# A change to a kernel

A Trainium2 kernel in raw Bass for eight cores. Each change is traced through the code before it is run; then its result is given, and at the end why.

## The inputs

From the reference program:

~~~python
kernel_name = 'mk_decoder_preln_d1_seqx_r4_27d2e2'
~~~

The reference program's inputs, by name, type and shape, before any split over the cores:

~~~text
x: float32 [16, 256, 256]
ctx_1024: float32 [16, 256, 256]
mask_1x1xSxS2_ik0: int32 [1, 1, 256, 256]
L0_attn_Wq: float32 [256, 256]
L0_attn_Wk: float32 [256, 256]
L0_attn_Wv: float32 [256, 256]
L0_xattn_wq: float32 [256, 256]
L0_xattn_wk: float32 [256, 256]
L0_xattn_wv: float32 [256, 256]
L0_xattn_wo: float32 [256, 256]
L0_ffn_w1: float32 [8, 256, 128]
L0_ffn_b1: float32 [8, 128]
L0_ffn_w2: float32 [8, 128, 256]
L0_ffn_b2: float32 [8, 256]
L0_ffn_centroids: float32 [8, 256]
L0_ffn_w_route: float32 [8, 256]
~~~

## The kernel

This version passes the check below. Parts that the changes do not touch are left out, as marked.

~~~python
from contextlib import ExitStack
import concourse.bass as bass
from concourse import mybir
ALU = mybir.AluOpType
ACT = mybir.ActivationFunctionType
AX_X = mybir.AxisListType.X
F32 = mybir.dt.float32
F32R = mybir.dt.float32r
BF16 = mybir.dt.bfloat16
I32 = mybir.dt.int32
NCORES = 8
BATCHES = 16
NB = BATCHES // NCORES
P = 128
S = 256
T = S // P
D = 256
C = D // P
H = 16
DK = D // H
HC = P // DK
E = 8
DE = 128
EPS = 1e-5
MASKED = -float(2 ** 32)
LOWEST = -3.0e38
INV_SQRT_D = 1.0 / 16.0
INV_SQRT_DK = 0.25
NORM_MAX = 1e12
QROWS = 3 * DK
MROWS = QROWS + 1
STACK_AT = (0, P - MROWS)
STACK_END = (P - MROWS, P)
VW = 2 * DK
GROUP = 4
NGROUPS = NB * H // GROUP
NPROBS = 8
GROWS = 96
HEADS = NB * H
LAG = 8
PV_LAG = 2
STEPS = HEADS + LAG + PV_LAG
WARM = {"warm0": 21, "warm1": 2, "warm2": 1, "warm3": 3}
RAMP_WARM = [0, 2, 2, 2, 2, 2, 2, 2, 1, 2, 1, 1]
BEFORE = [("warm0", 0), ("wqk", 0), ("xT", 0), ("selfY", 0), ("warm1", 0), ("selfS", 0), ("selfV", 0), ("selfPT", 0),
          ("xT", 1), ("warm2", 0), ("selfO", 0), ("keys", 0), ("keys", 1), ("selfY", 1), ("alive", 0), ("x2T", 0),
          ("queries", 0), ("second_queries", 0), ("maskT", 0), ("selfS", 1), ("selfV", 1), ("values", 0), ("warm3", 0),
          ("selfPT", 1)]
BEFORE_BANK = {("wqk", 0): 0, ("xT", 0): 1, ("selfY", 0): 2, ("selfS", 0): 3, ("selfV", 0): 4, ("selfPT", 0): 6,
               ("xT", 1): 5, ("selfO", 0): 0, ("keys", 0): 1, ("keys", 1): 2, ("selfY", 1): 3, ("alive", 0): 4,
               ("x2T", 0): 5, ("queries", 0): 0, ("second_queries", 0): 6, ("maskT", 0): 4, ("selfS", 1): 3,
               ("selfV", 1): 5, ("values", 0): 4, ("selfPT", 1): 6}
DURING = {1: [("selfO", 1)], 2: [("values", 1)], 5: [("x2T", 1)], 7: [("queries", 1)],
          27: [("natural0", 0), ("natural1", 0)], 28: [("attT", 0)], 31: [("wo", 0)], 36: [("x3T", 0)],
          37: [("logits", 0)], 39: [("logitsT", 0)]}
MAX_STEP = {GROUP * g + GROUP: g for g in range(NGROUPS)}
PV_STEP = {GROUP * g + GROUP - 1 + LAG + PV_LAG: g for g in range(NGROUPS)}
AHEAD = {40: 1, 41: 1}
AFTER = [("hidden0", 0), ("hidden1", 0), ("natural0", 1), ("natural1", 1), ("hidden2", 0), ("gatesT", 0),
         ("rest2", 0), ("attT", 1), ("gate0", 0), ("gate1", 0), ("hidden3", 0), ("wo", 1), ("rest3", 0),
         ("gate2", 0), ("gate3", 0), ("sum0", 0), ("x3T", 1), ("sum1", 0), ("logits", 1), ("hidden0", 1),
         ("logitsT", 1), ("hidden1", 1), ("sum2", 0), ("hidden2", 1), ("gatesT", 1), ("rest2", 1), ("hidden3", 1),
         ("gate0", 1), ("gate1", 1), ("rest3", 1), ("gate2", 1), ("gate3", 1), ("sum0", 1), ("sum1", 1), ("sum2", 1)]
HALVED = {(f"hidden{name[4]}", b) for name, b in AFTER if name.startswith("rest")}
SUMS = [(e, part) for pair in range(E // 2) for part in range(2) for e in (2 * pair, 2 * pair + 1)]
SUMMED = {"sum0": SUMS[:9], "sum1": SUMS[9:12], "sum2": SUMS[12:]}
FREED = ("gate2", 1)
NBANKS = 7
CROSS_BANKS = (4, 5, 6)
def place_work():
    bank, turn, uses = {}, {}, [0] * NBANKS
    def put(item, k):
        bank[item] = k
        uses[k] += 1
        turn[item] = uses[k]
    for item in BEFORE:
        if item[0] not in WARM:
            put(item, BEFORE_BANK[item])
    before = list(uses)
    n = 0
    for step in range(STEPS):
        if step in MAX_STEP:
            put(("max", MAX_STEP[step]), CROSS_BANKS[n % len(CROSS_BANKS)])
            n += 1
        for item in DURING.get(step, []):
            put(item, CROSS_BANKS[n % len(CROSS_BANKS)])
            n += 1
# ... lines 88 to 97 left out
BANK, TURN, USES_BEFORE = place_work()
SPLIT = ("xT", "selfY", "selfV", "selfPT", "x2T", "attT", "x3T")
FIRST_QUERIES = ("queries", "second_queries")
WV_SELF, WQ, WK, WV, WO = range(5)
PAIRS = [i ^ HC for i in range(32)]
def wait(engine, semaphore, value):
    if value > 0:
        engine.wait_ge(semaphore, value)
def decoder_layer(nc, x, ctxT_in, mask, Wq, Wk, weights, w1, b1, w2, b2, cent, routes,
                  c_ident, c_onehot, c_cos, c_sin, out):
    with ExitStack() as stack:
        def sb(name, shape, dt=F32):
            return stack.enter_context(nc.sbuf_tensor(name, shape, dt))
        def parts(name, shape):
            return sb(name + "_hi", shape, F32R), sb(name + "_lo", shape, F32R)
        def bank(name):
            return stack.enter_context(nc.psum_tensor(name, [P, 2, 256], F32))
        def sem(name):
            return stack.enter_context(nc.semaphore(name))
# ... lines 117 to 119 left out
        work_ps = scores_ps + scoresT_ps + [bank(f"work{k}_ps") for k in range(len(CROSS_BANKS))]
        ident = sb("ident", [P, P])
        ident_b = sb("ident_b", [P, P], BF16)
        cos_k = sb("cos_k", [P, S])
# ... lines 124 to 172 left out
        kstack = sb("kstack", [P, H, S], F32R)
        qstack = sb("qstack", [P, NB, H, S], F32R)
        vals = [sb(f"vals{b}", [P, T, H, VW]) for b in range(NB)]
        maxima = sb("maxima", [P, NB, T, H])
        mrow = sb("mrow", [GROUP, 2, S], F32R)
        probs = sb("probs", [P, NPROBS, T, S])
        att = sb("att", [P, GROUP, S])
        att_rec = sb("att_rec", [P, NB, T, H])
        logits_s = sb("logits_s", [P, NB, S])
# ... lines 182 to 190 left out
        gatesT = [sb(f"gatesT{b}", [GROWS, S], F32R) for b in range(NB)]
        w2s = [qstack[:, 0, 8 * k:8 * k + 8, :] for k in range(2)]
        gated = [[t[:, 8 * k:8 * k + 8, :] for k in range(2)] for t in (kstack[:], qstack[:, 1])]
        hidden = [probs[:, 4 * b:4 * b + 4].rearrange("p a t s -> p (a t) s") for b in range(NB)]
# ... lines 195 to 244 left out
        k_paired, k_mixed, k_summed, k_rounded, k_split = (
            [sem(f"k{b}_{step}") for b in range(NB)] for step in ("paired", "mixed", "summed", "rounded", "split"))
        q_shuffled = sem("q_shuffled")
        q_turned = sem("q_turned")
# ... lines 249 to 254 left out
        k_stacked = [sem(f"k_stacked{b}{c}") for b in range(NB) for c in range(C)]
        q_stacked = [sem(f"q_stacked{b}{c}") for b in range(NB) for c in range(C)]
        scores_ready = sem("scores_ready")
        max_found = sem("max_found")
        mrow_loaded = [sem("mrow_even_loaded"), sem("mrow_odd_loaded")]
        scoresT_ready = sem("scoresT_ready")
        probs_ready = sem("probs_ready")
# ... lines 262 to 275 left out
        def W(name, b):
            return work_ps[BANK[name, b]]
        def begin(pe, name, b):
            wait(pe, work_copied[BANK[name, b]], TURN[name, b] - 1)
        def ready(engine, name, b):
            engine.wait_ge(work_ready[BANK[name, b]], TURN[name, b])
        def copied(engine, name, b):
            engine.wait_ge(work_copied[BANK[name, b]], TURN[name, b])
        def taken(ins, name, b):
            ins.then_inc(work_copied[BANK[name, b]], 1)
        def experts_parts(i):
            return [(t[:, i] if i < 2 else u[:, 4 * (i - 2):4 * (i - 1)]).rearrange("p a b -> p (a b)")
                    for t, u in zip(w1s, w2s)]
        first_mixed = probs[:, 0].rearrange("p t s -> p (t s)")
        def keys_raw(c):
            return rope[c][:, 1].bitcast(F32), rope[c][:, 0].bitcast(F32)
        def queries_parts(b):
            if b == 0:
                places = [probs[:, k].rearrange("p t s -> p (t s)") for k in range(2)]
                return [place.bitcast(F32R) for place in places], (places[1], places[0])
            places = [rope[0][:, k] for k in range(2)]
            return places, (places[1].bitcast(F32), places[0].bitcast(F32))
        block = stack.enter_context(nc.Block())
        @block.sync
        def _(sp):
            outv = out.rearrange("b (t p) d -> p b t d", p=P)
            xv = x.rearrange("b (t p) d -> p b t d", p=P)
            def load_weight(i):
                sp.dma_start(raw_weight[i], weights[i]).then_inc(weight_loaded[i], 16)
            sp.dma_start(xr[:, 0], xv[:, 0]).then_inc(x_loaded[0], 16)
            sp.dma_start(raw_qk[0], Wq.rearrange("(c p) d -> p c d", p=P)).then_inc(raw_loaded[0], 16)
            sp.dma_start(ident[:], c_ident).then_inc(loaded["ident"], 16)
            load_weight(WV_SELF)
            sp.dma_start(xr[:, 1], xv[:, 1]).then_inc(x_loaded[1], 16)
            load_weight(WK)
            for c in range(C):
                sp.dma_start(raw_ctx[:, c], ctxT_in[c]).then_inc(ctx_loaded[c], 16)
            sp.dma_start(raw_mask, mask.rearrange("a b (t p) k -> p (a b t) k", p=P)).then_inc(loaded["mask"], 16)
            sp.dma_start(cos_k[:], c_cos).then_inc(loaded["cos"], 16)
            sp.dma_start(sin_k[:], c_sin).then_inc(loaded["sin"], 16)
            load_weight(WQ)
            load_weight(WV)
            sp.dma_start(cent_s[:], cent).then_inc(loaded["cent"], 16)
            sp.wait_ge(minus_set, 1)
            sp.wait_ge(stacks_zeroed, 1)
            for b in range(NB):
                row = STACK_AT[b] + QROWS
                sp.dma_start(kstack[row:row + 1].bitcast(F32), minus[:].bitcast(F32)).then_inc(loaded["minus"], 16)
            sp.dma_start(raw_routes[:], routes).then_inc(loaded["routes"], 16)
            sp.dma_start(b1T[:], b1).then_inc(loaded["b1"], 16)
            load_weight(WO)
            sp.wait_ge(b2_zeroed, 1)
            for r in range(3):
                sp.dma_start(b2raw[32 * r:32 * r + E], b2).then_inc(b2_loaded, 16)
            def load_experts(i):
                wait(sp, experts_split, i)
                dst = raw_experts[:].rearrange("p (e j) -> p e j", e=E if i < 2 else E // 2)
                src = w1[:, i] if i < 2 else w2[:, 4 * (i - 2):4 * (i - 1)]
                sp.dma_start(dst, src).then_inc(experts_loaded[i], 16)
            load_experts(0)
            sp.dma_start(raw_onehot, c_onehot.rearrange("r (e p) -> r e p", e=E)).then_inc(loaded["onehot"], 16)
            def stack_part(j, b, c, r, src, semaphore):
                rows_ = slice(STACK_AT[b] + r, STACK_AT[b] + QROWS, 3)
                stack_ = kstack[rows_, HC * c:HC * c + HC] if j == 0 else qstack[rows_, b, HC * c:HC * c + HC]
                sp.dma_start(stack_.bitcast(F32), src.bitcast(F32)).then_inc(semaphore, 16)
            def stack_keys(b, c):
                for part, places, made in ((0, (0, 2), k_rounded), (1, (1,), k_split)):
                    sp.wait_ge(made[b], c + 1)
                    for r in places:
                        stack_part(0, b, c, r, rope[c][:, part, b * S:(b + 1) * S], k_stacked[C * b + c])
            def stack_queries(b, c):
                sp.wait_ge(stacks_zeroed, 2 + 2 * b + c)
                for part, places, made in ((0, (0, 1), q_rounded), (1, (2,), q_split)):
                    sp.wait_ge(made, C * b + c + 1)
                    for r in places:
                        stack_part(1, b, c, r, queries_parts(b)[0][part][:, c * S:(c + 1) * S], q_stacked[C * b + c])
            def send_maxima(g):
                b, h = divmod(GROUP * g, H)
                copied(sp, "max", g)
                sp.dma_start(qstack[STACK_AT[b] + QROWS:STACK_AT[b] + MROWS, b, h:h + GROUP].bitcast(F32),
                             mrow[:, g % 2].bitcast(F32)).then_inc(mrow_loaded[g % 2], 16)
            for c in range(C):
                stack_keys(0, c)
                stack_queries(0, c)
            for c in range(C):
                stack_keys(1, c)
            for g in range(NGROUPS):
                send_maxima(g)
                if g in (1, 3):
                    stack_queries(1, g // 2)
                if g in (2, 5, 7):
                    load_experts(1 + (2, 5, 7).index(g))
            for b in range(NB):
                for t in range(T):
                    copied(sp, f"out{t}", b)
                    sp.dma_start(outv[:, b, t], xr[:, b, t]).then_inc(stored, 16)
            sp.wait_ge(stored, 16 * NB * T)
        @block.gpsimd
        def _(pool):
            g = nc.gpsimd
            for t, value in ((half_c, 0.5), (three_c, 3.0), (sixteenth_c, 1.0 / 16.0), (power_c, -0.5),
                             (logit_scale, 1.0)):
                g.memset(t[:], value).then_inc(small_set, 1)
            pool.wait_ge(small_set, 5)
            g.memset(b2raw[:], 0.0).then_inc(b2_zeroed, 1)
            g.memset(minus[:].bitcast(F32), -1.0).then_inc(minus_set, 1)
            g.memset(kstack[:].bitcast(F32), 0.0).then_inc(stacks_zeroed, 1)
            def zero_queries(b, c):
                g.memset(qstack[:, b, HC * c:HC * c + HC].bitcast(F32), 0.0).then_inc(stacks_zeroed, 1)
            def root(l, b):
                n = NB * l + b
                pool.wait_ge(ln_var, n + 1)
                g.tensor_tensor(rs0[:, n, 0:2], var[:, n, 0:2], power_c[:, 0:2], ALU.pow).then_inc(ln_power, 1)
# ... lines 389 to 392 left out
                def then(ins):
                    done[0] += 1
                    ins.then_inc(cosn_ready, 1)
                    pool.wait_ge(cosn_ready, done[0])
# ... lines 397 to 406 left out
            def mask_bits():
                pool.wait_ge(loaded["mask"], 16)
                g.tensor_scalar(maskN[:], raw_mask, 0.0, MASKED, ALU.is_equal, ALU.mult).then_inc(mask_made, 1)
            def low_part(dst, src, hi):
                return g.tensor_tensor(dst, src, hi.bitcast(F32), ALU.subtract)
            def split_weight(i, nth):
                pool.wait_ge(weights_rounded, nth)
                low_part(wT[1][:, i], raw_weight[i], wT[0][:, i]).then_inc(weights_split[i], 1)
            def split_context(c):
                pool.wait_ge(ctx_rounded, c + 1)
                low_part(ctxT[1][:, c], raw_ctx[:, c], ctxT[0][:, c]).then_inc(ctx_split, 1)
            def mix_keys(b, c):
                pool.wait_ge(k_paired[b], c + 1)
                pool.wait_ge(loaded["sin"], 16)
                pairs = keys_raw(c)[1][:, b * S:(b + 1) * S]
                g.tensor_tensor(pairs, pairs, sin_k[:], ALU.mult).then_inc(k_mixed[b], 1)
            def sum_keys(b, c):
                turned, pairs = (t[:, b * S:(b + 1) * S] for t in keys_raw(c))
                pool.wait_ge(k_mixed[b], c + 1)
                if b == 0:
                    pool.wait_ge(k_turned, c + 1)
                else:
                    copied(pool, "keys", c)
                g.tensor_tensor(turned, turned, pairs, ALU.add).then_inc(k_summed[b], 1)
            def split_keys(b, c):
                k = slice(b * S, (b + 1) * S)
                pool.wait_ge(k_rounded[b], c + 1)
                low_part(rope[c][:, 1, k], keys_raw(c)[0][:, k], rope[c][:, 0, k]).then_inc(k_split[b], 1)
            def turn_queries(b):
                (hi, lo), (turned, pairs) = queries_parts(b)
                copied(pool, "alive", 0)
                for c in range(C):
# ... lines 439 to 442 left out
                    if c == C - 1:
                        copied(pool, "queries", b)
                    else:
                        pool.wait_ge(q_turned_first, 1)
                    g.tensor_tensor(turned[:, k], turned[:, k], pairs[:, k], ALU.add).then_inc(q_summed, 1)
                    pool.wait_ge(q_rounded, C * b + c + 1)
                    low_part(lo[:, k], turned[:, k], hi[:, k]).then_inc(q_split, 1)
            def split_experts(i):
                pool.wait_ge(experts_rounded, i + 1)
                hi, lo = experts_parts(i)
                low_part(lo, raw_experts[:], hi).then_inc(experts_split, 1)
            def low_gated(b, i):
                pool.wait_ge(gated_rounded, 4 * b + i + 1)
                k = slice(2 * i, 2 * i + 2)
                low_part(gated[b][1][:, k], hidden[b][:, k], gated[b][0][:, k]).then_inc(gated_split[b][i], 1)
            def centroid_norms():
                v = cent_n[:, 1:2]
                pool.wait_ge(cent_square, 2)
                g.tensor_tensor(cent_n[:, 2:3], v, power_c[0:E, 0:1], ALU.pow).then_inc(cent_newton, 1)
                pool.wait_ge(cent_newton, 1)
                g.tensor_tensor(cent_n[:, 3:4], cent_n[:, 2:3], cent_n[:, 2:3], ALU.mult).then_inc(cent_newton, 1)
                pool.wait_ge(cent_newton, 2)
                g.tensor_tensor(cent_n[:, 4:5], cent_n[:, 3:4], v, ALU.mult).then_inc(cent_newton, 1)
                pool.wait_ge(cent_newton, 3)
                g.tensor_scalar(cent_n[:, 5:6], cent_n[:, 4:5], -0.5, 1.5, ALU.mult, ALU.add).then_inc(cent_newton, 1)
                pool.wait_ge(cent_newton, 4)
                g.tensor_tensor(logit_scale[0:E], cent_n[:, 5:6], cent_n[:, 2:3], ALU.mult).then_inc(cent_newton, 1)
            root(0, 0)
            pool.wait_ge(loaded["ident"], 16)
            g.tensor_copy(ident_b[:], ident[:]).then_inc(ident_rounded, 1)
            pool.wait_ge(xn_ready[0], 1)
            zero_queries(0, 0)
# ... lines 475 to 526 left out
        def _(act):
# ... lines 528 to 530 left out
            def round_weight(i):
                act.wait_ge(weight_loaded[i], 16)
                a.copy(wT[0][:, i], raw_weight[i]).then_inc(weights_rounded, 1)
            def round_context(c):
                act.wait_ge(ctx_loaded[c], 16)
                a.copy(ctxT[0][:, c], raw_ctx[:, c]).then_inc(ctx_rounded, 1)
            def round_experts(i):
                act.wait_ge(experts_loaded[i], 16)
                a.copy(experts_parts(i)[0], raw_experts[:]).then_inc(experts_rounded, 1)
            def round_out(name, b):
                ready(act, name, b)
                hi, lo = parts_of[name][b]
                a.copy(hi[:], W(name, b)[:]).then_inc(rounded[name], 1)
            def round_keys(b, c):
                k = slice(b * S, (b + 1) * S)
                act.wait_ge(k_summed[b], c + 1)
                a.copy(rope[c][:, 0, k], keys_raw(c)[0][:, k]).then_inc(k_rounded[b], 1)
            def centre(l, b):
                n = NB * l + b
                act.wait_ge(ln_var, n + 1)
                for t in range(T):
                    last = a.activation(rows[b][:, t], xr[:, b, t], ACT.Identity, bias=neg_mean[:, n, t:t + 1])
                last.then_inc(ln_centred, 1)
            def scale_rows(l, b):
                n = NB * l + b
                act.wait_ge(ln_centred, l + 1)
                act.wait_ge(ln_newton, 3 * n + 3)
                for t in range(T):
                    last = a.activation(rows[b][:, t], rows[b][:, t], ACT.Copy, scale=rstd[:, n, t:t + 1])
                last.then_inc(xn_ready[b], 1)
            def round_queries(b, c):
                act.wait_ge(q_summed, C * b + c + 1)
                k = slice(c * S, (c + 1) * S)
                (hi, lo), (turned, pairs) = queries_parts(b)
                a.copy(hi[:, k], W(FIRST_QUERIES[c], 0)[:, 0] if b == 0 else turned[:, k]).then_inc(q_rounded, 1)
            def copy_values(b):
                ready(act, "values", b)
                act.wait_ge(vals_set, b + 1)
                taken(a.copy(vals[b][:, :, :, 0:DK], W("values", b)[:].rearrange("p t (h d) -> p t h d", h=H)),
                      "values", b)
            def spread_alive():
                act.wait_ge(mask_made, 2)
                for t in range(T):
                    a.activation(alive_b[:, t], dead[:, t:t + 1].to_broadcast([P, P]), ACT.Copy, bias=1.0,
                                 scale=1.0 / MASKED).then_inc(alive_spread, 1)
            def make_mask():
                act.wait_ge(mask_made, 2)
                for t in range(T):
                    a.activation(maskN[:, t], maskN[:, t], ACT.Identity, bias=dead[:, t:t + 1]).then_inc(
                        mask_ready, 1)
            def copy_mask():
                ready(act, "maskT", 0)
                taken(a.copy(maskT[:], W("maskT", 0)[:]), "maskT", 0)
            def self_softmax(b):
                act.wait_ge(self_bias_ready, b + 1)
                for t in range(T):
                    last = a.activation(rows[b][:, t], W("selfS", b)[:, t], ACT.Exp, bias=self_bias[:, b, t:t + 1],
                                        accum_out=self_sum[:, b, t:t + 1])
                taken(last, "selfS", b)
            def softmax(i):
                act.wait_ge(scoresT_ready, i + 1)
                if i == 0:
                    for w in weights_split:
                        act.wait_ge(w, 1)
                wait(act, pv_done, (i - NPROBS) // GROUP + 1)
                a.activation(probs[:, i % NPROBS], scoresT_ps[i % 2][:], ACT.Exp, scale=INV_SQRT_DK).then_inc(
                    probs_ready, 1)
            def round_maxima(g):
                ready(act, "max", g)
                wait(act, mrow_loaded[g % 2], 16 * (g // 2))
                taken(a.copy(mrow[:, g % 2], W("max", g)[0:GROUP, 0, :]), "max", g)
            def copy_attention(k):
                act.wait_ge(pv_done, 2 * k + 2)
                half = k % 2
                if half == 0 and k:
                    copied(act, "natural1", 0)
                a.copy(att[:, 2 * half:2 * half + 2, :], pv_ps[:]).then_inc(att_copied, 1)
            def scaled_logits(b):
                ready(act, "logits", b)
                act.wait_ge(vals_set, 4)
                act.wait_ge(cent_newton, 5)
                taken(a.activation(logits_s[0:2 * E, b], W("logits", b)[0:2 * E, 0, :], ACT.Copy,
                                   scale=logit_scale[:]), "logits", b)
            def gate_exponentials(b):
                act.wait_ge(gate_shift, b + 1)
                a.activation(expd[:, b], shifted[:, b], ACT.Exp).then_inc(gate_exp, 1)
            def gates_out(b):
                ready(act, "gatesT", b)
                a.copy(gatesT[b][:], W("gatesT", b)[0:GROWS, 0, :]).then_inc(gatesT_rounded, 1)
            def expert_rows(b, i):
                name = f"hidden{i}"
                ready(act, name, b)
                for k in range(2):
                    e = 2 * i + k
                    last = a.activation(hidden[b][:, e], W(name, b)[:, k], ACT.Gelu, bias=b1T[:, e:e + 1])
                taken(last, name, b)
            def round_gated(b, i):
                copied(act, f"gate{i}", b)
                a.copy(gated[b][0][:, 2 * i:2 * i + 2], hidden[b][:, 2 * i:2 * i + 2]).then_inc(gated_rounded, 1)
            act.wait_ge(work_ready[BANK["wqk", 0]], TURN["wqk", 0])
            a.activation(wqk[0][:], W("wqk", 0)[:], ACT.Copy, scale=INV_SQRT_D).then_inc(wqk_rounded, 1)
# ... lines 632 to 660 left out
            round_weight(WO)
            act.wait_ge(loaded["routes"], 16)
            a.copy(cwT[0][:], raw_routes[:]).then_inc(routes_rounded, 1)
            def round_constants():
                act.wait_ge(b2_loaded, 48)
                a.copy(b2s[:], b2raw[:]).then_inc(b2_rounded, 1)
                act.wait_ge(loaded["b1"], 16)
                act.wait_ge(loaded["onehot"], 16)
                a.copy(onehot[:], raw_onehot).then_inc(onehot_rounded, 1)
            round_constants()
            centre(1, 1)
            during = {2: [lambda: copy_values(1)], 3: [lambda: scale_rows(1, 1)], 5: [lambda: round_out("x2T", 1)],
                      6: [lambda: round_experts(0)],
                      8: [lambda: round_queries(1, 0)], 11: [lambda: round_queries(1, 1)],
                      20: [lambda: round_experts(1)], 28: [lambda: round_out("attT", 0)],
                      36: [lambda: round_out("x3T", 0)], 37: [lambda: scaled_logits(0)],
                      41: [lambda: gate_exponentials(0)], 42: [lambda: a.preload_act_table(ACT.Gelu)]}
            for step in range(STEPS + 1):
                for k in range(NGROUPS // 2):
                    if PV_STEP.get(step - 1) == 2 * k + 1:
                        copy_attention(k)
                if 0 <= step - LAG < HEADS:
                    softmax(step - LAG)
                if step in MAX_STEP:
                    round_maxima(MAX_STEP[step])
                for action in during.get(step, []):
                    action()
            act.wait_ge(pv_done, NGROUPS)
            expert_rows(0, 0)
            gates_out(0)
            expert_rows(0, 1)
            round_out("attT", 1)
            round_gated(0, 0)
            expert_rows(0, 2)
            round_gated(0, 1)
            expert_rows(0, 3)
            a.preload_act_table(ACT.Exp)
            round_gated(0, 2)
            round_out("x3T", 1)
            round_gated(0, 3)
            scaled_logits(1)
            gate_exponentials(1)
            a.preload_act_table(ACT.Gelu)
            expert_rows(1, 0)
# ... lines 705 to 713 left out
        def _(dve):
            v = nc.vector
            def carry(i):
                v.memset(carrier[:, i:i + 1], 0.0)
            def moments(l, b):
# ... lines 719 to 721 left out
                elif l == 1:
                    copied(dve, "selfO", b)
                else:
                    copied(dve, "wo", b)
                carry(0)
# ... lines 727 to 735 left out
                if l == 2:
                    v.tensor_scalar(var[:, n, 2:4], mv[:, n, 0:2, 1], 1e-37, None, ALU.max)
                if l < 2 and b == 1:
                    v.tensor_scalar(neg_mean[:, n, 0:2], mv[:, n, 0:2, 0], -1.0, None, ALU.mult)
# ... lines 740 to 762 left out
            def split_out(name, b):
                dve.wait_ge(rounded[name], b + 1)
                hi, lo = parts_of[name][b]
                taken(v.tensor_tensor(lo[:], W(name, b)[:], hi[:].bitcast(F32), ALU.subtract), name, b)
            def find_alive():
                dve.wait_ge(mask_made, 1)
                v.tensor_reduce(dead[:], maskN[:], AX_X, ALU.max, negate=True).then_inc(mask_made, 1)
            def turned_masks():
                ready(dve, "alive", 0)
                dve.wait_ge(loaded["cos"], 16)
                dve.wait_ge(loaded["sin"], 16)
                v.tensor_tensor(cos_q[:], cos_k[:], W("alive", 0)[:, 0, :], ALU.mult)
                taken(v.tensor_tensor(sin_q[:], sin_k[:], W("alive", 0)[:, 0, :], ALU.mult), "alive", 0)
            def self_maximum(b):
                ready(dve, "selfS", b)
                v.tensor_reduce(self_bias[:, b], W("selfS", b)[:], AX_X, ALU.max, negate=True).then_inc(
                    self_bias_ready, 1)
            def add_self_attention(b):
                copied(dve, "selfS", b)
                v.reciprocal(self_rec[:, b], self_sum[:, b]).then_inc(self_rec_ready, 1)
                dve.wait_ge(self_rec_ready, b + 1)
                ready(dve, "selfO", b)
                for t in range(T):
                    last = v.scalar_tensor_tensor(xr[:, b, t], W("selfO", b)[:, t], self_rec[:, b, t:t + 1],
                                                  xr[:, b, t], ALU.mult, ALU.add)
                taken(last, "selfO", b)
            def turn_keys(b, c):
                k = slice(b * S, (b + 1) * S)
                turned, pairs = (t[:, k] for t in keys_raw(c))
                ready(dve, "keys", c)
                dve.wait_ge(loaded["cos"], 16)
                v.stream_shuffle(pairs, W("keys", c)[:, b], PAIRS).then_inc(k_paired[b], 1)
                ins = v.tensor_tensor(turned, W("keys", c)[:, b], cos_k[:], ALU.mult)
                if b == 0:
                    ins.then_inc(k_turned, 1)
                else:
                    taken(ins, "keys", c)
            def pair_first_queries(c):
                ready(dve, FIRST_QUERIES[c], 0)
                ps = W(FIRST_QUERIES[c], 0)
                v.stream_shuffle(ps[:, 1], ps[:, 0], PAIRS).then_inc(q_shuffled, 1)
            def turn_first_queries(c):
                dve.wait_ge(q_shuffled, c + 1)
                ps = W(FIRST_QUERIES[c], 0)
                v.tensor_tensor(ps[:, 0], ps[:, 0], cos_q[:], ALU.mult).then_inc(q_turned, 1)
            def mix_first_queries(c):
                dve.wait_ge(q_shuffled, c + 1)
                ps = W(FIRST_QUERIES[c], 0)
                v.tensor_tensor(first_mixed[:, c * S:(c + 1) * S], ps[:, 1], sin_q[:], ALU.mult).then_inc(q_mixed, 1)
            def sum_first_queries(c):
                dve.wait_ge(q_turned, c + 1)
                dve.wait_ge(q_mixed, c + 1)
                ps = W(FIRST_QUERIES[c], 0)
                v.tensor_tensor(ps[:, 0], ps[:, 0], first_mixed[:, c * S:(c + 1) * S], ALU.add).then_inc(q_summed, 1)
            def split_first_queries(c):
                dve.wait_ge(q_rounded, c + 1)
                k = slice(c * S, (c + 1) * S)
                hi, lo = queries_parts(0)[0]
                ps = W(FIRST_QUERIES[c], 0)
                v.tensor_tensor(lo[:, k], ps[:, 0], hi[:, k].bitcast(F32), ALU.subtract).then_inc(q_split, 1)
                dve.wait_ge(q_split, c + 1)
                taken(v.memset(carrier[:, 6 + c:7 + c], 0.0), FIRST_QUERIES[c], 0)
# ... lines 825 to 838 left out
            def head_max(i):
                b, h = divmod(i, H)
                dve.wait_ge(scores_ready, i + 1)
                if i == 0:
                    dve.wait_ge(mask_ready, T)
                carry(2 + i % 2)
                for t in range(T):
                    ps = scores_ps[i % 2][:, t]
                    last = v.tensor_tensor_reduce(ps, ps, maskN[:, t], 1.0, LOWEST, ALU.add, ALU.max,
                                                  maxima[:, b, t, h:h + 1])
                last.then_inc(max_found, 1)
            def normalise_attention(b, t):
                name = f"natural{t}"
                ready(dve, name, b)
                heads = W(name, b)[:].rearrange("p a (g w) -> p (a g) w", w=VW)
                v.reciprocal(att_rec[:, b, t], heads[:, :, DK]).then_inc(att_rec_ready, 1)
                dve.wait_ge(att_rec_ready, T * b + t + 1)
                taken(v.tensor_tensor(rows[b][:, t].rearrange("p (h d) -> p h d", h=H), heads[:, :, 0:DK],
                                      att_rec[:, b, t].unsqueeze(2).to_broadcast([P, H, DK]), ALU.mult), name, b)
            def add_attention(b):
                ready(dve, "wo", b)
                taken(v.tensor_tensor(xr[:, b], xr[:, b], W("wo", b)[:], ALU.add), "wo", b)
# ... lines 861 to 895 left out
            def gates_low_part(b):
                dve.wait_ge(gatesT_rounded, b + 1)
                taken(v.tensor_tensor(gatesT[b][32:32 + E], W("gatesT", b)[32:32 + E, 0, :],
                                      gatesT[b][32:32 + E].bitcast(F32), ALU.subtract), "gatesT", b)
            def apply_gate(b, i):
                name = f"gate{i}"
                copied(dve, f"hidden{i}", b)
                ready(dve, name, b)
                k = slice(2 * i, 2 * i + 2)
                taken(v.tensor_tensor(hidden[b][:, k], hidden[b][:, k], W(name, b)[:], ALU.mult), name, b)
            def round_experts(i):
                dve.wait_ge(experts_loaded[i], 16)
                v.tensor_copy(experts_parts(i)[0], raw_experts[:]).then_inc(experts_rounded, 1)
            def low_gated(b, i):
                dve.wait_ge(gated_rounded, 4 * b + i + 1)
                k = slice(2 * i, 2 * i + 2)
                v.tensor_tensor(gated[b][1][:, k], hidden[b][:, k], gated[b][0][:, k].bitcast(F32),
                                ALU.subtract).then_inc(gated_split[b][i], 1)
            def add_experts(b, t):
                name = f"out{t}"
                ready(dve, name, b)
                taken(v.tensor_tensor(xr[:, b, t], xr[:, b, t], W(name, b)[:, 0], ALU.add), name, b)
# ... lines 918 to 954 left out
            def centroid_squares():
                dve.wait_ge(loaded["cent"], 16)
                carry(5)
                v.tensor_tensor_reduce(cent_sq[:], cent_s[:], cent_s[:], 1.0, 0.0, ALU.mult, ALU.add,
                                       cent_n[:, 0:1]).then_inc(cent_square, 1)
                dve.wait_ge(cent_square, 1)
                v.tensor_scalar(cent_n[:, 1:2], cent_n[:, 0:1], 1e-24, None, ALU.max).then_inc(cent_square, 1)
            during = {1: [lambda: add_self_attention(1)], 2: [lambda: moments(1, 1)], 3: [lambda: normalise(1, 1)],
                      5: [lambda: split_out("x2T", 1)], 7: [lambda: pair_queries(1)], 18: [centroid_squares],
# ... lines 964 to 1001 left out
        def _(pe):
            t_ = nc.tensor
            def transposed(dst, src):
                for c in range(C):
                    for t in range(T):
                        last = t_.transpose(dst[:, c, t * P:(t + 1) * P], src[:, t, c * P:(c + 1) * P], ident[:])
                return last
            def accumulate(dst, factors):
                terms = []
                for left, right in factors:
                    terms += [(left[0], right[0]), (left[0], right[1]), (left[1], right[0])]
                for i, (left, right) in enumerate(terms):
                    last = t_.matmul(dst, left, right, start=i == 0, stop=i == len(terms) - 1)
                return last
            def product(dst, left, right, late=1, low_ready=None, other_ready=None):
                other, low = ((0, 1), (1, 0)) if late == 0 else ((1, 0), (0, 1))
                for ready_, (l, r) in ((None, (0, 0)), (other_ready, other), (low_ready, low)):
                    if ready_:
                        ready_()
                    for m in range(2):
                        for c in range(C):
                            last = t_.matmul(dst[:, m], left[l][:, c, m * P:(m + 1) * P], right[r][:, c, :],
                                             start=(l, r, m, c) == (0, 0, 0, 0),
                                             stop=(l, r) == low and m == 1 and c == C - 1)
                return last
            def first_queries():
# ... lines 1028 to 1031 left out
                for l, r in ((0, 0), (1, 0), (0, 1)):
                    if r == 1:
                        copied(pe, "x2T", 0)
                    for m, name in enumerate(FIRST_QUERIES):
                        for c in range(C):
                            last = t_.matmul(W(name, 0)[:, 0], wq[l][:, c, m * P:(m + 1) * P], x2T[0][r][:, c, :],
                                             start=(l, r, c) == (0, 0, 0), stop=r == 1 and c == C - 1)
                        if r == 1:
                            last.then_inc(work_ready[BANK[name, 0]], 1)
            def weight(i):
                pe.wait_ge(weights_split[i], 1)
                return [t[:, i] for t in wT]
            def of_batch(b):
                return [t[:, :, b * S:(b + 1) * S] for t in ctxT]
            def make_wqk(ps):
                for w in raw_loaded:
                    pe.wait_ge(w, 16)
                for m in range(2):
                    for c in range(C):
                        last = t_.matmul(ps[:, m], raw_qk[0][:, c, m * P:(m + 1) * P], raw_qk[1][:, c, :],
                                         start=c == 0, stop=c == C - 1)
                return last
            def keep_warm(n):
                for _ in range(n):
                    t_.matmul(pv_ps[:].rearrange("p a b -> p (a b)"), nc.const_aps.tensor(1.0, [P, P], BF16),
                              nc.const_aps.tensor(1.0, [P, 2 * S], BF16), start=True, stop=True)
            def work(name, b, halves=(0, 1)):
# ... lines 1059 to 1063 left out
                elif name in ("xT", "x2T", "x3T"):
                    pe.wait_ge(xn_ready[b], ("xT", "x2T", "x3T").index(name) + 1)
                    pe.wait_ge(loaded["ident"], 16)
                    last = transposed(ps, rows[b])
                elif name == "selfY":
# ... lines 1069 to 1084 left out
                    pe.wait_ge(ctx_split, C)
                    wk = weight(WK)
                    last = accumulate(ps[:].rearrange("p b t -> p (b t)"),
                                      [([w[:, c, b * P:(b + 1) * P] for w in wk], [x_[:, c, :] for x_ in ctxT])
                                       for c in range(C)])
                elif name == "values":
                    last = product(ps, of_batch(b), weight(WV))
                elif (name, b) == ("queries", 0):
                    first_queries()
                    return
                elif name == "queries":
                    pe.wait_ge(rounded["x2T"], b + 1)
                    last = product(ps, weight(WQ), x2T[b], 1, lambda: copied(pe, "x2T", b))
                elif name == "alive":
                    pe.wait_ge(alive_spread, T)
                    for t in range(T):
                        last = t_.matmul(ps[:, 0, t * P:(t + 1) * P], alive_b[:, t], ident[:], start=True, stop=True)
                elif name == "maskT":
                    pe.wait_ge(mask_ready, T)
                    last = transposed(ps, maskN[:])
                elif name == "max":
                    pe.wait_ge(max_found, GROUP * b + GROUP)
                    batch, h = divmod(GROUP * b, H)
                    for t in range(T):
                        last = t_.transpose(ps[0:GROUP, 0, t * P:(t + 1) * P], maxima[:, batch, t, h:h + GROUP], ident[:])
                elif name.startswith("natural"):
                    t = int(name[7])
                    pe.wait_ge(att_copied, 2 * b + 2)
                    flat = ps[:].rearrange("p a b -> p (a b)")
                    for g in range(GROUP):
                        last = t_.transpose(flat[:, g * P:(g + 1) * P], att[:, g, t * P:(t + 1) * P], ident[:])
                elif name == "attT":
                    for t in range(T):
                        copied(pe, f"natural{t}", b)
                    last = transposed(ps, rows[b])
                elif name == "wo":
                    pe.wait_ge(rounded["attT"], b + 1)
                    last = product(ps, attT[b], weight(WO), 0, lambda: copied(pe, "attT", b))
                elif name == "logits":
                    pe.wait_ge(rounded["x3T"], b + 1)
                    pe.wait_ge(routes_split, 1)
                    for w, x_ in ((0, 0), (1, 0), (0, 1)):
                        if x_:
                            copied(pe, "x3T", b)
                        for c in range(C):
                            last = t_.matmul(ps[0:2 * E, 0, :], cwT[w][:, c, :], x3T[b][x_][:, c, :],
                                             start=(w, x_, c) == (0, 0, 0), stop=x_ == 1 and c == C - 1)
                elif name == "logitsT":
                    copied(pe, "logits", b)
                    for t in range(T):
                        last = t_.transpose(ps[:, 0, t * P:(t + 1) * P], logits_s[:, b, t * P:(t + 1) * P], ident[:])
                elif name == "gatesT":
                    pe.wait_ge(gates_ready, b + 1)
                    for t in range(T):
                        last = t_.transpose(ps[0:GROWS, 0, t * P:(t + 1) * P], gates[:, b, t, :], ident[:])
                elif name.startswith("hidden"):
                    i = int(name[6])
# ... lines 1142 to 1146 left out
                elif name.startswith("gate"):
# ... lines 1148 to 1150 left out
                    for k in range(2):
                        last = t_.matmul(ps[:, k], onehot[:, 2 * i + k, :], gatesT[b][:], start=True, stop=True)
                if halves[-1] == 1:
                    last.then_inc(work_ready[BANK[name, b]], 1)
            def sum_experts(b, products):
                if products[0] == SUMS[0]:
# ... lines 1157 to 1161 left out
                    for t in range(T):
                        t_.matmul(W(f"out{t}", b)[:, 0], gatesT[b][:, t * P:(t + 1) * P], b2s[:], start=True, stop=False)
                pieces = [(e, part, t) for e, part in products for t in range(T)]
                if b == NB - 1 and products[-1] == SUMS[-1]:
                    pieces.sort(key=lambda piece: piece[2])
                for e, part, t in pieces:
                    if e % 2 == 0 and t == 0:
                        if part == 0:
                            pe.wait_ge(gated_rounded, 4 * b + e // 2 + 1)
                        else:
                            pe.wait_ge(gated_split[b][e // 2], 1)
                    for w in w2s[:2 - part]:
                        last = t_.matmul(W(f"out{t}", b)[:, 0], gated[b][part][:, e, t * P:(t + 1) * P], w[:, e, :],
                                         start=False, stop=(e, part) == SUMS[-1])
                    if (e, part) == SUMS[-1]:
                        last.then_inc(work_ready[BANK[f"out{t}", b]], 1)
            def scores(i):
                b, h = divmod(i, H)
                if h % HC == 0:
                    pe.wait_ge(k_stacked[C * b + h // HC], 48)
                    pe.wait_ge(q_stacked[C * b + h // HC], 48)
                if i < 2:
                    wait(pe, work_copied[i], USES_BEFORE[i])
                wait(pe, max_found, i - 1)
                for t in range(T):
                    last = t_.matmul(scores_ps[i % 2][:, t], qstack[0:STACK_END[b], b, h, t * P:(t + 1) * P],
                                     kstack[0:STACK_END[b], h, :],
                                     start=True, stop=True)
                last.then_inc(scores_ready, 1)
            def scoresT(i):
                b, h = divmod(i, H)
                g = i // GROUP
                if i % GROUP == 0:
                    pe.wait_ge(mrow_loaded[g % 2], 16 * (g // 2 + 1))
                if i == 0:
                    pe.wait_ge(loaded["minus"], 16 * NB)
                    copied(pe, "maskT", 0)
                    pe.wait_ge(ident_rounded, 1)
                if i < 2:
                    wait(pe, work_copied[2 + i], USES_BEFORE[2 + i])
                wait(pe, probs_ready, i - 1)
                for t in range(T):
                    t_.matmul(scoresT_ps[i % 2][:, t], kstack[0:STACK_END[b], h, t * P:(t + 1) * P],
                              qstack[0:STACK_END[b], b, h, :],
                              start=True, stop=False)
                    last = t_.matmul(scoresT_ps[i % 2][:, t], ident_b[:], maskT[:, t], start=False, stop=True)
                last.then_inc(scoresT_ready, 1)
            def attend(g):
                b, h0 = divmod(GROUP * g, H)
                pe.wait_ge(probs_ready, GROUP * g + GROUP)
                if g % 2 == 0:
                    wait(pe, att_copied, g // 2)
                if g % (H // GROUP) == 0:
                    copied(pe, "values", b)
                for t in range(T):
                    for j in range(GROUP):
                        last = t_.matmul(pv_ps[VW * j:VW * j + VW, g % 2], vals[b][:, t, h0 + j, :],
                                         probs[:, (GROUP * g + j) % NPROBS, t], start=t == 0, stop=t == T - 1)
                last.then_inc(pv_done, 1)
            for name, b in BEFORE:
                if name in WARM:
                    keep_warm(WARM[name])
                elif name == "second_queries":
                    continue
                else:
                    work(name, b)
            for step in range(STEPS):
                if step < HEADS:
                    scores(step)
                if step < len(RAMP_WARM):
                    keep_warm(RAMP_WARM[step])
                if 0 <= step - LAG < HEADS:
                    scoresT(step - LAG)
                if step in MAX_STEP:
                    work("max", MAX_STEP[step])
                if step in PV_STEP:
                    attend(PV_STEP[step])
                for name, b in DURING.get(step, []):
                    work(name, b)
                for k in range(AHEAD.get(step, 0)):
                    work(*AFTER[sum(n for s_, n in AHEAD.items() if s_ < step) + k])
            for name, b in AFTER[sum(AHEAD.values()):]:
                if name.startswith("sum"):
                    sum_experts(b, SUMMED[name])
                elif name.startswith("rest"):
                    work(f"hidden{name[4]}", b, (1,))
                elif (name, b) in HALVED:
                    work(name, b, (0,))
                else:
                    work(name, b)
def shape_constants():
    import numpy as np
    ident = np.eye(P, dtype=np.float32)
    onehot = np.zeros((GROWS, E, P), np.float32)
    for e in range(E):
# ... lines 1257 to 1262 left out
    sin = np.repeat(np.sin(angle).astype(np.float32) * sign, HC, axis=0)
    return {"c_ident": ident, "c_onehot": onehot.reshape(GROWS, E * P), "c_cos": cos, "c_sin": sin}
def kernel(x, ctx_1024, mask_1x1xSxS2_ik0, L0_attn_Wq, L0_attn_Wk, L0_attn_Wv, L0_xattn_wq, L0_xattn_wk, L0_xattn_wv,
           L0_xattn_wo, L0_ffn_w1, L0_ffn_b1, L0_ffn_w2, L0_ffn_b2, L0_ffn_centroids, L0_ffn_w_route):
# ... lines 1267 to 1270 left out
    def turned(w):
        return np.asarray(w).T.reshape(C, P, -1).transpose(1, 0, 2)
    def dims_first(w):
        return np.asarray(w).reshape(C, HC, DK, D).transpose(0, 2, 1, 3).reshape(D, D)
# ... lines 1275 to 1287 left out
    }
    whole = {name: np.ascontiguousarray(a) for name, a in whole.items()}
    per_core = []
    for core in range(NCORES):
# ... lines 1292 to 1298 left out
    args = [nc.dram_tensor(f"in_{name}", per_core[0][name].shape, _mybir.dt.from_np(per_core[0][name].dtype),
                           kind="ExternalInput").ap() for name in names]
    args.append(nc.dram_tensor("out_dram", (NB, S, D), F32, kind="ExternalOutput").ap())
# ... lines 1302 to 1306 left out
~~~

## The check

Each version is built for the chip and then run in the instruction-level simulator with its race detector on. The run must end, and the outputs must be finite and agree with the reference within bounds. A version can fail by a data race, a semaphore race, a deadlock, NaN or inf, wrong values, a read of memory that it has not written, or a refusal by the build. The simulator fills memory that was never written with NaN and refuses most reads of bytes that still belong to an earlier tile.

## Change 1, to the kernel above

~~~diff
--- before.py
+++ after.py
@@ -38,8 +38,12 @@
 GROWS = 96
 HEADS = NB * H
 LAG = 8
+PAIR_LAG = 6
 PV_LAG = 2
 STEPS = HEADS + LAG + PV_LAG
+MAX_GROUPS = [(0, 2), (2, 2), (4, 2), (6, 2)] + [(h, GROUP) for h in range(8, HEADS, GROUP)]
+MAX_GROUP_OF = {h: g for g, (h, n) in enumerate(MAX_GROUPS)}
+SCOREST_STEP = {h + (PAIR_LAG if h < 8 else LAG): h for h in range(HEADS)}
 WARM = {"warm0": 21, "warm1": 2, "warm2": 1, "warm3": 3}
 RAMP_WARM = [0, 2, 2, 2, 2, 2, 2, 2, 1, 2, 1, 1]
 BEFORE = [("warm0", 0), ("wqk", 0), ("xT", 0), ("selfY", 0), ("warm1", 0), ("selfS", 0), ("selfV", 0), ("selfPT", 0),
@@ -53,8 +57,8 @@
 DURING = {1: [("selfO", 1)], 2: [("values", 1)], 5: [("x2T", 1)], 7: [("queries", 1)],
           27: [("natural0", 0), ("natural1", 0)], 28: [("attT", 0)], 31: [("wo", 0)], 36: [("x3T", 0)],
           37: [("logits", 0)], 39: [("logitsT", 0)]}
-MAX_STEP = {GROUP * g + GROUP: g for g in range(NGROUPS)}
-PV_STEP = {GROUP * g + GROUP - 1 + LAG + PV_LAG: g for g in range(NGROUPS)}
+MAX_STEP = {h + n: g for g, (h, n) in enumerate(MAX_GROUPS)}
+PV_STEP = {step + PV_LAG: h // GROUP for step, h in SCOREST_STEP.items() if h % GROUP == GROUP - 1}
 AHEAD = {40: 1, 41: 1}
 AFTER = [("hidden0", 0), ("hidden1", 0), ("natural0", 1), ("natural1", 1), ("hidden2", 0), ("gatesT", 0),
          ("rest2", 0), ("attT", 1), ("gate0", 0), ("gate1", 0), ("hidden3", 0), ("wo", 1), ("rest3", 0),
@@ -350,21 +354,22 @@
                     for r in places:
                         stack_part(1, b, c, r, queries_parts(b)[0][part][:, c * S:(c + 1) * S], q_stacked[C * b + c])
             def send_maxima(g):
-                b, h = divmod(GROUP * g, H)
+                i, n = MAX_GROUPS[g]
+                b, h = divmod(i, H)
                 copied(sp, "max", g)
-                sp.dma_start(qstack[STACK_AT[b] + QROWS:STACK_AT[b] + MROWS, b, h:h + GROUP].bitcast(F32),
-                             mrow[:, g % 2].bitcast(F32)).then_inc(mrow_loaded[g % 2], 16)
+                sp.dma_start(qstack[STACK_AT[b] + QROWS:STACK_AT[b] + MROWS, b, h:h + n].bitcast(F32),
+                             mrow[0:n, g % 2].bitcast(F32)).then_inc(mrow_loaded[g % 2], 16)
             for c in range(C):
                 stack_keys(0, c)
                 stack_queries(0, c)
             for c in range(C):
                 stack_keys(1, c)
-            for g in range(NGROUPS):
+            for g, (h, n) in enumerate(MAX_GROUPS):
                 send_maxima(g)
-                if g in (1, 3):
-                    stack_queries(1, g // 2)
-                if g in (2, 5, 7):
-                    load_experts(1 + (2, 5, 7).index(g))
+                if h + n in (8, 16):
+                    stack_queries(1, (h + n) // 8 - 1)
+                if h + n in (12, 24, 32):
+                    load_experts(1 + (12, 24, 32).index(h + n))
             for b in range(NB):
                 for t in range(T):
                     copied(sp, f"out{t}", b)
@@ -598,7 +603,8 @@
             def round_maxima(g):
                 ready(act, "max", g)
                 wait(act, mrow_loaded[g % 2], 16 * (g // 2))
-                taken(a.copy(mrow[:, g % 2], W("max", g)[0:GROUP, 0, :]), "max", g)
+                n = MAX_GROUPS[g][1]
+                taken(a.copy(mrow[0:n, g % 2], W("max", g)[0:n, 0, :]), "max", g)
             def copy_attention(k):
                 act.wait_ge(pv_done, 2 * k + 2)
                 half = k % 2
@@ -679,8 +685,8 @@
                 for k in range(NGROUPS // 2):
                     if PV_STEP.get(step - 1) == 2 * k + 1:
                         copy_attention(k)
-                if 0 <= step - LAG < HEADS:
-                    softmax(step - LAG)
+                if step in SCOREST_STEP:
+                    softmax(SCOREST_STEP[step])
                 if step in MAX_STEP:
                     round_maxima(MAX_STEP[step])
                 for action in during.get(step, []):
@@ -1103,10 +1109,11 @@
                     pe.wait_ge(mask_ready, T)
                     last = transposed(ps, maskN[:])
                 elif name == "max":
-                    pe.wait_ge(max_found, GROUP * b + GROUP)
-                    batch, h = divmod(GROUP * b, H)
+                    i, n = MAX_GROUPS[b]
+                    pe.wait_ge(max_found, i + n)
+                    batch, h = divmod(i, H)
                     for t in range(T):
-                        last = t_.transpose(ps[0:GROUP, 0, t * P:(t + 1) * P], maxima[:, batch, t, h:h + GROUP], ident[:])
+                        last = t_.transpose(ps[0:n, 0, t * P:(t + 1) * P], maxima[:, batch, t, h:h + n], ident[:])
                 elif name.startswith("natural"):
                     t = int(name[7])
                     pe.wait_ge(att_copied, 2 * b + 2)
@@ -1190,8 +1197,8 @@
                 last.then_inc(scores_ready, 1)
             def scoresT(i):
                 b, h = divmod(i, H)
-                g = i // GROUP
-                if i % GROUP == 0:
+                if i in MAX_GROUP_OF:
+                    g = MAX_GROUP_OF[i]
                     pe.wait_ge(mrow_loaded[g % 2], 16 * (g // 2 + 1))
                 if i == 0:
                     pe.wait_ge(loaded["minus"], 16 * NB)
@@ -1230,8 +1237,8 @@
                     scores(step)
                 if step < len(RAMP_WARM):
                     keep_warm(RAMP_WARM[step])
-                if 0 <= step - LAG < HEADS:
-                    scoresT(step - LAG)
+                if step in SCOREST_STEP:
+                    scoresT(SCOREST_STEP[step])
                 if step in MAX_STEP:
                     work("max", MAX_STEP[step])
                 if step in PV_STEP:
~~~

### Trace

1. The hunks in order.
 - Constants: adds `PAIR_LAG = 6`, `MAX_GROUPS`, `MAX_GROUP_OF` and `SCOREST_STEP`.
 - `MAX_STEP` and `PV_STEP` are rebuilt from these. `place_work` reads `MAX_STEP`, so cross banks 4 to 6 rotate differently.
 - `send_maxima`: DMA of `mrow[0:n]` into `n` heads of the maximum row of `qstack`.
 - SP loop: ten groups, with `stack_queries(1, ·)` and `load_experts` keyed by `h + n`.
 - `round_maxima`: copies n rows.
 - ACT loop: `softmax` at `SCOREST_STEP`.
 - `max` work: transposes n columns.
 - `scoresT`: waits on `mrow_loaded` at the first head of each group.
 - PE loop: `scoresT` at `SCOREST_STEP`.

2. Tables by hand. `MAX_GROUPS` is (0,2),(2,2),(4,2),(6,2),(8,4),(12,4),(16,4),(20,4),(24,4),(28,4), ten groups covering 32 heads. `MAX_STEP` is 2:0, 4:1, 6:2, 8:3, 12:4, 16:5, 20:6, 24:7, 28:8, 32:9. `SCOREST_STEP` puts heads 0 to 7 at steps 6 to 13 and heads 8 to 31 at steps 16 to 39, with no step used twice. `PV_STEP` is 11:0, 15:1, 21:2, 25:3, 29:4, 33:5, 37:6, 41:7. `STEPS` is still 42, so the last attend runs, and `copy_attention(3)` falls at step 42, inside `range(STEPS + 1)`.

3. Cross banks. Placement takes max before `DURING`, as PE does. The first trips are selfO1 bank 4, max0 bank 5, values1 bank 6, max1 bank 4, x2T1 bank 5, max2 bank 6, queries1 bank 4, max3 bank 5. A middle trip is natural0 bank 4, natural1 bank 5, max8 bank 6. The last are x3T bank 4, logits bank 5, logitsT bank 6. Does a bank wait form a cycle? max0 at step 2 needs selfV1 taken, which selfO1 at step 1 needs already. max1 at step 4 needs `add_self_attention(1)`, DVE's action at step 1. max2 at step 6 needs `copy_values(1)`, ACT's action at step 2. The printed lines form no cycle. The tail of `place_work` is left out.

4. Semaphore counts of `mrow`. Group 2 reuses slot 0: `wait(act, mrow_loaded[g % 2], 16 * (g // 2))` asks for 16 before the copy, and the DMA follows `copied(sp, "max", g)`. So group 2's increments cannot mix with group 0's. `scoresT(8)` uses group 4 and asks mrow_loaded[0] for 48, after groups 0, 2 and 4. `scoresT(28)` uses group 9 and asks mrow_loaded[1] for 80, its fifth use. The counts agree.

5. Operands with n = 2. The transpose writes `ps[0:2, 0, ...]` from two fp32 columns; ACT copies 2 partitions starting at 0; the DMA moves 2 × 256 words on both sides. For groups of two, every row read was written by the matching `[0:n]` copy.

6. `pv_ps`. `RAMP_WARM` has 12 entries, so `keep_warm(1)` runs at step 11, where `attend(0)` now sits too. Could the warm matmul overwrite sums? In the PE loop `keep_warm` precedes `attend` within a step, and step 12 has none. The Trainium skill says that matmuls start and complete in program order. `attend` begins with `start=t == 0`, so this place is sound.

7. Reuse of `probs` slots by later heads. `softmax(8)` waits for pv_done 1, from `attend(0)` at step 11, before the softmax at step 16. `attend(2)` at step 21 waits for att_copied 1, made at ACT's step 16. These waits hold.

8. First use of `probs`. Who owned slots 0 and 1 before `softmax(0)`? `queries_parts(0)` gives `places = [probs[:, k].rearrange(...) for k in range(2)]`: the high and low query parts of batch 0 are slots 0 and 1. `stack_queries(0, c)` sends `queries_parts(b)[0][part][:, c * S:(c + 1) * S]` by DMA, counting on `q_stacked[C * b + c]`. For c = 1 three DMAs read columns 256 to 511 of slots 0 and 1.

9. What makes `softmax(0)` follow those reads? Its waits are `scoresT_ready` 1 and the `weights_split` semaphores; the `pv_done` value is not positive. None is `q_stacked[1]`. The only printed wait for it is in `scores(i)`, at `h % HC == 0`, thus at head 8, with `pe.wait_ge(q_stacked[C * b + h // HC], 48)`.

10. In the old order, step 8 ran `scores(8)` and then `scoresT(0)`. PE had therefore passed q_stacked[1] ≥ 48 before producing scoresT_ready 1, and `softmax(0)` inherited that order. Now `scoresT(0)` runs at step 6 and `scoresT(1)` at step 7, both before `scores(8)`. PE has waited only for q_stacked[0] by then.

11. Does another route restore the order? `scoresT(0)` waits for mrow_loaded[0] ≥ 16. SP issues that DMA after the c = 1 query DMAs, and before those issues it waits for `q_rounded` and `q_split`, which say only that the sources were made. SP does not wait for the query DMAs to finish. The Trainium skill's DMA page states that completion is not FIFO per issuing engine, and that a DMA on few SDMA engines says nothing about an earlier one's other engines. The maxima DMA has two rows, so k is 2, while the query reads cover 128 partitions of source. Its completion does not prove the query reads finished.

12. Other waits of ACT. The works of steps 0 to 6 (selfO, values, x2T, max 0 to 2) carry no printed wait on q_stacked[1]. The `weights_split` waits concern raw weights. ACT's lines 632 to 660 are left out, as are parts of `turn_queries` and `work`, but the wait that carried this order is visible and has been bypassed. So `a.activation(probs[:, i % NPROBS], ...)` at i = 0 and i = 1 writes columns 256 to 511 of slots 0 and 1 with nothing ordering it after the DMA reads.

13. Remaining places. `stack_queries(1, 0)` follows the group ending at 8 and `stack_queries(1, 1)` the one ending at 16, the same heads as before; `load_experts` also keeps its heads 12, 24 and 32. `softmax(0)` now precedes ACT's `round_experts(0)` in step 6. Whether the pool splits WO before the experts lies in left-out lines, so no cycle is claimed.

14. Weighing. Counts, banks and operands hold. The fault met first is a write after read on `probs` slots 0 and 1: `softmax(0)` and `softmax(1)` against the `stack_queries(0, 1)` DMAs. The order is absent on every schedule, even where the timing would be kind, so a race detector should report it. A hang through the unseen pool order is only possible. The forecast is a data race.

Verdict before the run: it fails with a data race (chance of passing: 12 in 100).

### Result

The version failed with a data race.

~~~text
RaceCondition: Single-core race (core 0)
WRITE(probs) without proper synchronization with prior op READ(probs) that updates q_stacked01 to 32, but this WRITE only waited on q_stacked01 >= 0. The prior op is SDMA packets on HWDGE queue of SP (qSPDynamicHW) engines 0,1,2,3,4,5,6,7,8,9,10,11,12,13,14,15 (#34 on engine 0).
Prior Instruction I-98 :  SP DMACopy out=[dt.float32@qstack_set+10240:[[24576, 16], [256, 8], [1, 256]]] in=[dt.float32@probs_set+256:[[4096, 128], [1, 1], [1, 256]]] queue=qSPDynamicHW mode=Copy oob_is_err=True cce_op=AluOpType.bypass single_packet=False ant_dge_precooked=False  update:S[q_stacked01]+=16
Current Instruction I-424 : ACT Activation wait:S[weight4_split]>=1 out=[dt.float32@probs_set:[[4096, 128], [1, 512]]] in=[dt.float32@scoresT0_ps_set:[[512, 128], [1, 512]], 0, 0.25, 0] func=ActivationFunctionType.Exp  update:S[probs_ready]++1
~~~

## Trying a fix

Steps 8 to 12 found this. Prior I-98 is the `r = 1` query DMA, raising `q_stacked01` to 32; I-424 is `softmax(0)` writing `probs`. `SCOREST_STEP` dropped the inherited wait. ACT needs `q_stacked[1]` at 48, for all three DMAs; this also covers `softmax(1)` and slot 1.

~~~diff
--- before.py
+++ after.py
@@ -596,4 +596,5 @@
                 act.wait_ge(scoresT_ready, i + 1)
                 if i == 0:
+                    act.wait_ge(q_stacked[1], 48)
                     for w in weights_split:
                         act.wait_ge(w, 1)
~~~

The wait for 48 puts every column read of slots 0 and 1 before `softmax(0)`; `softmax(1)` follows on ACT. SP issues those DMAs before the maxima DMA that `scoresT(0)` already needs, so no new cycle appears. I-424 also names the last weight wait, which speaks against a hang there. The remaining risk is another order, in left-out lines, that `scores(8)` used to carry. A pass is likely. Chance of passing: 86 in 100.

The patched version passed the check.

The run confirms that the one wait closes the reported race and that no second fault shows in the simulator; the patched version was not run on a chip. The patch cures the fault and keeps `PAIR_LAG` and the groups of two. It gives up the freedom of the first Exp to start while those query DMAs are still reading. PE could wait instead, in `scoresT(0)`, which would also hold PE's later work.

## Why change 1 failed

An engine's write over bytes that an earlier DMA reads must be ordered after that DMA has finished reading; its full completion count shows that, here 3 × 16 = 48 for the three DMAs. Before the change this came from PE's `pe.wait_ge(q_stacked[C * b + h // HC], 48)` in `scores(8)`, ahead of `scoresT(0)` within step 8, and ACT inherited it through `scoresT_ready`. On a chip nothing orders the pair in the failing version either: a late read would stack probabilities as queries (not run).

The trace in hindsight. The forecast was right. Steps 8 to 11 decided it. The message settles what step 12 left open, whether a left-out line restores the order: none does. Step 3's "which selfO1 at step 1 needs already" rested on left-out lines of `work`. Step 13's doubt about a hang is settled for the simulator: the patched version keeps the step order and ends. Step 14's second pair, `softmax(1)`, is not named by the message, but the same printed lines leave it open and the patch covers it.

To carry over. When a change lets one instruction run earlier, list the waits it inherited from work formerly ahead of it, and check every buffer it reads or writes for earlier accesses, those of DMAs included, that only those waits covered.
